# A change to a kernel

A Trainium2 kernel in raw Bass. Each change is traced through the code before it is run; then its result is given, and at the end why.

## The inputs

From the reference program:

~~~python
kernel_name = 'mk_vit_tower_d1_tok_img1024_r4_2a5c5e'
~~~

The reference program's inputs, by name, type and shape:

~~~text
x: float32 [64, 3, 96, 96]
L0_tok_W: float32 [768, 256]
L0_tok_b: float32 [256]
L0_tok_cls_token: float32 [1, 1, 256]
L0_tok_pos_emb: float32 [37, 256]
L0_attn_W0: float32 [256, 256]
L0_attn_Wkv: float32 [512, 256]
L0_attn_bkv: float32 [512]
L0_attn_eta: float32 []
L0_ffn_clip_x: float32 [1]
L0_ffn_clip_down: float32 [1]
L0_ffn_w_gate: float32 [704, 256]
L0_ffn_w_up: float32 [704, 256]
L0_ffn_w_down: float32 [256, 704]
~~~

## The kernel

This version passes the check below. Parts that the changes do not touch are left out, as marked.

~~~python
from contextlib import ExitStack
import numpy as np
import concourse.bass as bass
from concourse import mybir
F32 = mybir.dt.float32
F32R = mybir.dt.float32r
BF16 = mybir.dt.bfloat16
I8 = mybir.dt.int8
ALU = mybir.AluOpType
ACT = mybir.ActivationFunctionType
AX_X = mybir.AxisListType.X
AX_XY = mybir.AxisListType.XY
ABSMAX = bass.bass_isa.ReduceOp.absmax
P = 128
B = 64
D = 256
KD = D // P
FEAT = 16 * 16 * 3
KF = FEAT // P
STEPS = 37
NT = (STEPS - 1) // 2
I = 704
TAIL = I - (I // P) * P
MI = I // P + 1
NGU = 2 * I // P
TOK = 1 + NT * P
NC = 5
TC = TOK // NC
EPS = 1e-5
QMAX = 127.0
ERR_SCALE = 2.0 / (B * D)
assert TC * NC == TOK and TC <= 512 and 2 * I == NGU * P and TAIL == 64
def build(nc, x, w_tok, cls_rows, pos, w0t, wvt, bias_rows, factor_row, w_gu, w_down, eye, out):
    ctx = ExitStack()
    with ctx:
        def sb(name, shape, dt=F32):
            return ctx.enter_context(nc.sbuf_tensor(name, shape, dt))
        def bank(name, dt=F32, n=512):
            return ctx.enter_context(nc.psum_tensor(name, [P, n], dt))
        def sem(name):
            return ctx.enter_context(nc.semaphore(name))
# ... lines 42 to 44 left out
        ident = sb("ident", [P, P])
        identb = sb("identb", [P, P], BF16)
        ones = sb("ones", [P, P])
        u_sb = sb("u_sb", [P, KD, D])
        wv = sb("wv", [P, KD, D])
# ... lines 50 to 52 left out
        factors = sb("factors", [P, 3])
        etac, clipc = factors[:, 0:1], factors[:, 1:3]
        negbv = sb("negbv", [P, D])
        eps = sb("eps", [P, 1])
# ... lines 57 to 64 left out
        xp = sb("xp", [P, 2, KF, P])
        xp_hi = sb("xp_hi", [P, 2, KF, P], F32R)
        xp_lo = sb("xp_lo", [P, 2, KF, P], F32R)
# ... lines 68 to 81 left out
        x2t = sb("x2t", [P, KD, TOK])
        amax = sb("amax", [P, NT + 1])
        crow = sb("crow", [1, 11, D])
        c_in, c_pos, c_bv, c_h, c_xn, c_xc, c_err, c_hv, c_h2, c_xn2, c_out = (crow[:, n, :] for n in range(11))
        cstat = sb("cstat", [1, 24])
        cxt = sb("cxt", [P, KD])
# ... lines 88 to 113 left out
        p_u = [bank("p_u0"), bank("p_u1")]
        p_tok = bank("p_tok")
        p_r = bank("p_r")
        p_v = bank("p_v")
        p_t = bank("p_t")
        p_t2 = bank("p_t2")
        p_m = bank("p_m")
        t_ps = p_t[:, 0:2 * P].rearrange("p (k n) -> p k n", k=KD)
        t2_ps = p_t2[:, 0:2 * P].rearrange("p (k n) -> p k n", k=KD)
        wt_ps = p_t2[:, 2 * P:3 * P].bitcast(BF16).rearrange("p (k n) -> p k n", k=KD)
        g_ps = p_m[0:B, 0:B]
        xc_ps = p_m[:, B:B + 2 * B].rearrange("p (k n) -> p k n", k=KD)
        t1_ps = p_m[:, 3 * B:3 * B + 1]
        gu_bank = [(p_u[0], p_u[1]), (p_r, p_v), (p_t, p_m), (p_u[0], p_u[1]), (p_r, p_v), (p_tok, p_tok)]
        dn_bank = [p_t, p_v, p_t2]
        x_in = [sem("x_in0"), sem("x_in1")]
        wtok_in = [sem("wtok_in0"), sem("wtok_in1")]
        cls_in = sem("cls_in")
        factors_in = sem("factors_in")
        btok_in = sem("btok_in")
        bvb_in = sem("bvb_in")
        ident_in = sem("ident_in")
        negbv_ready = sem("negbv_ready")
        identb_ready = sem("identb_ready")
        wtok_hi_ready = sem("wtok_hi_ready")
        wtok_lo_ready = sem("wtok_lo_ready")
        xhi_ready = sem("xhi_ready")
        xlo_ready = sem("xlo_ready")
        pos_rest_in = sem("pos_rest_in")
        wv_in = sem("wv_in")
        pos_in = sem("pos_in")
        pos_head_in = sem("pos_head_in")
        ffn_in = sem("ffn_in")
        sig_done = sem("sig_done")
        consts = sem("consts")
        consts_dve = sem("consts_dve")
        u_ready = sem("u_ready")
        cls_dve = sem("cls_dve")
        cls_pe = sem("cls_pe")
        cls_act = sem("cls_act")
# ... lines 154 to 184 left out
        t2_done = sem("t2_done")
# ... lines 186 to 197 left out
        wt_ready = sem("wt_ready")
# ... lines 199 to 217 left out
        of_ready = sem("of_ready")
        out_done = sem("out_done")
        cout_all = sem("cout_all")
        cout_done = sem("cout_done")
        out_t = out.rearrange("b t e -> t b e")
        pos_t = pos[1:STEPS, :].rearrange("(j s) e -> s j e", s=2)
        LOOP = (2, 12)
        HEAD = 3
        NLOOP = (LOOP[1] - LOOP[0]) // 2
        assert LOOP[0] == 2 and LOOP[1] + 1 == NGU + 2 and LOOP[1] + 2 < NT - 2
        block = ctx.enter_context(nc.Block())
        @block.sync
        def _(sp):
            def load_x(j, slot):
                sp.dma_start(xp[:, slot], x[j]).then_inc(x_in[slot], 16)
            half = KF // 2
            load_x(0, 0)
            for k in range(0, KF, half):
                sp.dma_start(wtok[:, k:k + half], w_tok[:, k:k + half]).then_inc(wtok_in[k // half], 16)
            def load_pos(first, end, signal):
                for s in range(2):
                    sp.dma_start(posb[s * B:(s + 1) * B, first:end, :],
                                 pos_t[s:s + 1, first:end].to_broadcast([B, end - first, D])).then_inc(signal, 16)
            sp.dma_start(btok, bias_rows[0:1].to_broadcast([P, D])).then_inc(btok_in, 16)
            load_pos(0, 1, pos_in)
            sp.dma_start(wv[:], wvt).then_inc(wv_in, 16)
            sp.dma_start(w0[:], w0t).then_inc(wv_in, 16)
            sp.dma_start(ident[:], eye).then_inc(ident_in, 16)
            load_x(1, 1)
            sp.dma_start(bvb, bias_rows[1:2].to_broadcast([P, D])).then_inc(bvb_in, 16)
            load_pos(1, HEAD, pos_head_in)
            sp.wait_ge(xlo_ready, 1)
            load_x(2, 0)
            load_pos(HEAD, NT, pos_rest_in)
            sp.wait_ge(xlo_ready, 2)
            load_x(3, 1)
            sp.dma_start(wgu, w_gu).then_inc(ffn_in, 16)
            sp.dma_start(wdn, w_down).then_inc(ffn_in, 16)
            with sp.Fori(2, NT // 2) as n:
                for s in range(2):
                    sp.wait_ge(xlo_ready, 2 * n + s - 1)
                    load_x(2 * n + s, s)
            sp.wait_ge(cout_all, 1)
            sp.dma_start(out_t[0], c64[:]).then_inc(cout_done, 16)
            with sp.Fori(0, NT) as j:
                sp.wait_ge(of_ready, j + 1)
                sp.dma_start(out_t[bass.ds(2 * j + 1, 2)], h2[:, j, :]).then_inc(out_done, 16)
            sp.wait_ge(cout_done, 16)
            sp.wait_ge(out_done, 16 * NT)
        @block.tensor
        def _(pe):
            def tok(j, s, part):
                if part == 0:
                    pe.wait_ge(xlo_ready, j + 1)
                    if not (isinstance(j, int) and j < 1):
                        pe.wait_ge(h_ready, j)
                for k in range(part * KF // 2, (part + 1) * KF // 2):
                    pe.matmul(p_tok[:, 0:D], xp_hi[:, s, k, :], wtok_hi[:, k, :], start=(k == 0), stop=False)
                    pe.matmul(p_tok[:, 0:D], xp_hi[:, s, k, :], wtok_lo[:, k, :], start=False, stop=False)
                    mm = pe.matmul(p_tok[:, 0:D], xp_lo[:, s, k, :], wtok_hi[:, k, :], start=False, stop=(k == KF - 1))
                if part == 1:
                    mm.then_inc(tok_done, 1)
            def transpose1(j, s):
                pe.wait_ge(xn_ready, j + 1)
                for k in range(KD):
                    mm = pe.transpose(t_ps[:, k, :], xn[:, s, k * P:(k + 1) * P], ident[:])
                mm.then_inc(t_done, 1)
            def gram(j, s):
                pe.wait_ge(xt_ready, j + 1)
                if not (isinstance(j, int) and j < 1):
                    pe.wait_ge(xt2_ready, j)
                for k in range(KD):
                    mm = pe.matmul(g_ps, xt[:, s, k, 0:B], xt[:, s, k, B:P], start=(k == 0), stop=(k == KD - 1))
                mm.then_inc(g_done, 1)
            def correct(j, s):
                pe.wait_ge(ms_ready, j + 1)
                for k in range(KD):
                    pe.matmul(xc_ps[:, k, :], xn[0:B, s, k * P:(k + 1) * P], ms[:, s, B:P], start=True, stop=True)
                pe.matmul(t1_ps, ms[:, s, :], ones[0:B, 0:1], start=True, stop=True).then_inc(corr_done, 1)
            def value(j, s, k):
                if k == 0:
                    if not (isinstance(j, int) and j < 1):
                        pe.wait_ge(hv_ready, j)
                    else:
                        pe.wait_ge(cls_dve, 10)
                mm = pe.matmul(p_v[:, 0:D], xt[:, s, k, :], wv[:, k, :], start=(k == 0), stop=(k == KD - 1))
                if k == KD - 1:
                    mm.then_inc(v_done, 1)
            def error(j, s):
                pe.wait_ge(xt2_ready, j + 1)
                pe.wait_ge(ua_ready, j + 1)
                pe.wait_ge(ub_ready, j + 1)
                for k in range(KD):
                    mm = pe.matmul(p_r[:, 0:D], xt2[:, s, k, :], u_sb[:, k, :], start=(k == 0), stop=(k == KD - 1))
                mm.then_inc(r_done, 1)
            def update(j, s):
                pe.wait_ge(xc_ready, j + 1)
                pe.wait_ge(err_ready, j + 1)
                for k in range(KD):
                    mm = pe.matmul(p_u[k][:, 0:D], xc[:, s, k * P:(k + 1) * P], err[:, s, :],
                                   start=False, stop=False, skip_group_check=True)
                mm.then_inc(u_done, 1)
            def transpose2(j, s):
                pe.wait_ge(xn2_ready, j + 1)
                if isinstance(j, int) and j < 1:
                    pe.wait_ge(cls_dve, 16)
                else:
                    pe.wait_ge(x2t_ready, j)
                for k in range(KD):
                    mm = pe.transpose(t2_ps[:, k, :], xn2[:, s, k * P:(k + 1) * P], ident[:])
                mm.then_inc(t2_done, 1)
            def turn_gu(w, s):
                pe.wait_ge(wb_ready, w + 1)
                for k in range(KD):
                    mm = pe.transpose(wt_ps[:, k, :], wgub[:, s, k * P:(k + 1) * P], identb[:])
                mm.then_inc(wt_done, 1)
            def step(j, s):
                static = isinstance(j, int)
                error(j, s)
                if not static or j + 2 < NT:
                    tok(j + 2, s, 0)
                update(j, s)
                if not static or j + 1 < NT:
                    transpose1(j + 1, 1 - s)
                if not static or j + 2 < NT:
                    tok(j + 2, s, 1)
                if not static or j + 1 < NT:
                    gram(j + 1, 1 - s)
                    value(j + 1, 1 - s, 0)
                    correct(j + 1, 1 - s)
                    value(j + 1, 1 - s, 1)
                if not static or j > 0:
                    transpose2(j - 1, 1 - s)
                if not static or 2 <= j < NGU + 2:
                    turn_gu(j - 2, s)
            def keep_clock(n, bank):
                for _ in range(n):
                    pe.matmul(bank[:, 0:P], ones[:], ones[:], start=True, stop=True)
            def tok_part(x, w, ks, start=False, stop=False):
                for k in ks:
                    mm = pe.matmul(p_tok[:, 0:D], x[:, 0, k, :], w[:, k, :], start=start and k == ks[0],
                                   stop=stop and k == ks[-1])
                return mm
            pe.wait_ge(consts, 1)
            keep_clock(13, p_m)
            pe.wait_ge(cls_dve, 5)
            for k in range(KD):
                mm = pe.matmul(p_t[:, k:k + 1], c_xn[:, k * P:(k + 1) * P], ones[0:1, 0:1], start=True, stop=True)
            mm.then_inc(cls_pe, 1)
            low, high = range(0, KF // 2), range(KF // 2, KF)
            pe.wait_ge(xhi_ready, 1)
# ... lines 369 to 372 left out
            pe.wait_ge(wtok_hi_ready, 2)
            tok_part(xp_hi, wtok_hi, high)
            pe.wait_ge(xlo_ready, 1)
            tok_part(xp_lo, wtok_hi, range(KF))
            pe.wait_ge(wtok_lo_ready, 2)
            tok_part(xp_hi, wtok_lo, high, stop=True).then_inc(tok_done, 1)
            keep_clock(8, p_m)
            pe.wait_ge(ident_in, 16)
            pe.wait_ge(u_ready, 1)
            for k in range(KD):
                pe.matmul(p_u[k][:, 0:D], ident[:], u_sb[:, k, :], start=True, stop=True, skip_group_check=True)
            pe.wait_ge(cls_dve, 7)
            for k in range(KD):
                mm = pe.matmul(p_r[0:1, 0:D], cxt[:, k:k + 1], u_sb[:, k, :], start=(k == 0), stop=(k == KD - 1))
            mm.then_inc(cls_pe, 1)
            transpose1(0, 0)
            for k in range(KD):
                mm = pe.matmul(p_v[0:1, 0:D], cxt[:, k:k + 1], wv[:, k, :], start=(k == 0), stop=(k == KD - 1))
            mm.then_inc(cls_pe, 1)
            pe.wait_ge(cls_dve, 9)
            for k in range(KD):
                mm = pe.matmul(p_u[k][:, 0:D], c_xc[:, k * P:(k + 1) * P], c_err,
                               start=False, stop=False, skip_group_check=True)
            mm.then_inc(cls_pe, 1)
            gram(0, 0)
            tok(1, 1, 0)
            correct(0, 0)
            tok(1, 1, 1)
            value(0, 0, 0)
            value(0, 0, 1)
            step(0, 0)
            pe.wait_ge(cls_dve, 15)
            for k in range(KD):
                mm = pe.matmul(p_t2[:, k:k + 1], c_xn2[:, k * P:(k + 1) * P], ones[0:1, 0:1], start=True, stop=True)
            mm.then_inc(t2_done, 1)
            step(1, 1)
            pe.wait_ge(identb_ready, 1)
            with pe.Fori(1, 1 + NLOOP) as n:
                step(2 * n, 0)
                step(2 * n + 1, 1)
            for j in range(LOOP[1], NT):
                step(j, j % 2)
            pe.wait_ge(h_ready, NT)
            pe.wait_ge(wdnb_ready, 1)
# ... lines 417 to 425 left out
            pe.matmul(p_v[:, 0:D], ones[:], dscale[:].rearrange("p k n -> p (k n)"),
                      start=True, stop=True).then_inc(wdt_done, 1)
            def gate_up(c, m, first):
                if not first:
# ... lines 430 to 452 left out
            def down(t, s, first):
                pe.wait_ge(hq_ready, t + 1)
                if not first:
                    pe.wait_ge(od_ready, t - 2)
                for m in range(MI):
                    w = P if m < MI - 1 else TAIL
                    mm = pe.matmul(dn_bank[s][:, 0:D], hq[0:w, s, m, :], wdnt[0:w, m, :],
                                   start=(m == 0), stop=(m == MI - 1))
                mm.then_inc(dn_done, 1)
# ... lines 462 to 474 left out
        def _(act):
            def xt_copy(j, s):
                act.wait_ge(t_done, j + 1)
                act.activation(xt[:, s], t_ps, ACT.Copy)
                act.activation(xt2[:, s, :, 0:B], t_ps[:, :, 0:B], ACT.Copy).then_inc(xt_ready, 1)
            def std1(j, s):
                act.wait_ge(mv1_ready, j + 1)
                act.activation(sd1[:, s], mv1[:, s, 1:2], ACT.Sqrt, bias=eps[:]).then_inc(sd1_ready, 1)
            def std2(j, s):
                act.wait_ge(mv2_ready, j + 1)
                act.activation(sd2[:, s], mv2[:, s, 1:2], ACT.Sqrt, bias=eps[:]).then_inc(sd2_ready, 1)
            def u_copy(j):
                act.wait_ge(u_done, j + 1)
                act.activation(u_sb[:, 0, :], p_u[0][:, 0:D], ACT.Copy).then_inc(ua_ready, 1)
            def ms_copy(j, s):
                act.wait_ge(g_done, j + 1)
                act.activation(ms[:, s, B:P], g_ps, ACT.Identity, scale=negc[0:B, 0:1]).then_inc(ms_ready, 1)
            def x2t_copy(j, s):
                act.wait_ge(t2_done, j + 2)
                act.activation(x2t[:, :, bass.ds(j * P + 1, P)], t2_ps, ACT.Copy).then_inc(x2t_ready, 1)
            def x_hi(j, s):
                act.wait_ge(x_in[s], (j // 2 + 1) * 16 if isinstance(j, int) else (j - s) * 8 + 16)
                if not (isinstance(j, int) and j < 2):
                    act.wait_ge(tok_done, j - 1)
                act.activation(xp_hi[:, s], xp[:, s], ACT.Copy).then_inc(xhi_ready, 1)
            def quantise_gu(w, s):
                act.wait_ge(winv_ready, w + 1)
                act.activation(wgu8[:, s, :], wgu[:, w, :], ACT.Identity, scale=winv[:, bass.ds(w, 1)])\
                   .then_inc(w8_ready, 1)
                act.wait_ge(w8_ready, w + 1)
                act.activation(wgub[:, s, :], wgu8[:, s, :], ACT.Copy).then_inc(wb_ready, 1)
            def gu_copy(w):
                act.wait_ge(wt_done, w + 1)
                act.activation(wgut[:, :, bass.ds(w * P, P)], wt_ps, ACT.Copy).then_inc(wt_ready, 1)
            def step(j, s):
                static = isinstance(j, int)
                if not static or j > 1:
                    x2t_copy(j - 2, s)
                if not static or j + 3 < NT:
                    x_hi(j + 3, 1 - s)
                if not static or j > 0:
                    std2(j - 1, 1 - s)
                u_copy(j)
                if not static or j + 1 < NT:
                    xt_copy(j + 1, 1 - s)
                    ms_copy(j + 1, 1 - s)
                if not static or 2 <= j < NGU + 2:
                    quantise_gu(j - 2, s)
                if not static or j + 2 < NT:
                    std1(j + 2, s)
                if not static or 2 <= j < NGU + 2:
                    gu_copy(j - 2)
            act.wait_ge(factors_in, 16)
            act.activation(sig[:], clipc, ACT.Sigmoid).then_inc(sig_done, 1)
            act.preload_act_table(ACT.Sqrt)
            x_hi(0, 0)
            act.wait_ge(consts_dve, 1)
            act.wait_ge(cls_dve, 3)
            act.activation(cstat[:, 8:9], cstat[:, 7:8], ACT.Sqrt, bias=eps[0:1, :]).then_inc(cls_act, 1)
            half = KF // 2
            for k in range(2):
                act.wait_ge(wtok_in[k], 16)
                act.activation(wtok_hi[:, k * half:(k + 1) * half], wtok[:, k * half:(k + 1) * half], ACT.Copy)\
                   .then_inc(wtok_hi_ready, 1)
            act.wait_ge(consts, 1)
            act.wait_ge(consts_dve, 2)
            std1(0, 0)
            x_hi(1, 1)
            xt_copy(0, 0)
            act.wait_ge(cls_pe, 4)
            act.activation(u_sb[:, 0, :], p_u[0][:, 0:D], ACT.Copy).then_inc(ua_ready, 1)
            ms_copy(0, 0)
            std1(1, 1)
            x_hi(2, 0)
            step(0, 0)
            act.wait_ge(cls_dve, 13)
            act.activation(cstat[:, 18:19], cstat[:, 17:18], ACT.Sqrt, bias=eps[0:1, :]).then_inc(cls_act, 1)
            step(1, 1)
            with act.Fori(1, 1 + NLOOP) as n:
                step(2 * n, 0)
                step(2 * n + 1, 1)
            for j in range(LOOP[1], NT):
                step(j, j % 2)
            std2(NT - 1, 1)
            x2t_copy(NT - 2, 0)
            for k, src in enumerate((p_tok, p_r)):
                act.wait_ge(wdt_done, 1 + k)
                src = src[:, :].bitcast(BF16)
                act.activation(wdnt[:, 0:MI - 1, k * P:(k + 1) * P],
                               src[:, 0:(MI - 1) * P].rearrange("p (m n) -> p m n", n=P), ACT.Copy)
                act.activation(wdnt[0:TAIL, MI - 1, k * P:(k + 1) * P], src[0:TAIL, (MI - 1) * P:MI * P],
                               ACT.Copy).then_inc(wdt_ready, 1)
            x2t_copy(NT - 1, 1)
            act.wait_ge(wdt_done, 3)
            act.activation(drow[:], p_v[:, 0:D], ACT.Copy).then_inc(wdt_ready, 1)
            act.preload_act_table(ACT.Silu)
            act.wait_ge(xq8_ready, 1)
            act.activation(xq[:, :, 0:TC], xq8[:, :, 0:TC], ACT.Copy).then_inc(xq_ready, 1)
            def gate(c, m):
                w = P if m < MI - 1 else TAIL
                rows = m if m < MI - 1 else NGU - 1
                act.wait_ge(gate_done, MI * c + m + 1)
                if not isinstance(c, int):
                    act.wait_ge(ht_odd if m % 2 else ht_even, 3 * c + m // 2 - 2)
                act.activation(sg[0:w, m, :], gu_bank[m][0][0:w, 0:TC], ACT.Silu,
                               scale=gsc[0:w, rows:rows + 1]).then_inc(sg_ready, 1)
            def up(c, m):
                w = P if m < MI - 1 else TAIL
                if m < MI - 1:
                    act.wait_ge(up_done, (MI - 1) * c + m + 1)
                    src, scale = gu_bank[m][1][:, 0:TC], gsc[:, MI - 1 + m:MI + m]
                else:
                    src, scale = gu_bank[m][0][TAIL:P, 0:TC], gsc[TAIL:P, NGU - 1:NGU]
                act.activation(up_sb[0:w, m // 2, :], src, ACT.Identity, scale=scale).then_inc(up_ready, 1)
            def gate_up_chunk(c):
                for m in range(MI):
                    gate(c, m)
                    if m % 2:
                        up(c, m)
# ... lines 594 to 597 left out
            def hq_convert(t, s):
                act.wait_ge(hq8_ready, t + 1)
                if not isinstance(t, int):
                    act.wait_ge(dn_done, t - 2)
                act.activation(hq[:, s], hq8[:, s], ACT.Copy).then_inc(hq_ready, 1)
            hq_convert(1, 1)
            hq_convert(2, 2)
# ... lines 605 to 608 left out
        def _(pool):
            def pos_add(j):
                pool.tensor_tensor(posb[:, j, :], posb[:, j, :], btok, ALU.add).then_inc(pos_ready, 1)
            def hb_add(j, s):
                pool.wait_ge(h_ready, j + 1)
                if not (isinstance(j, int) and j < 2):
                    pool.wait_ge(hv_ready, j - 1)
                pool.tensor_tensor(hb[:, s, :], h[:, s, :], bvb, ALU.add).then_inc(hb_ready, 1)
            def xc_scale(j, s):
                pool.wait_ge(consts_dve, 2)
                pool.wait_ge(xn_ready, j + 1)
                if not (isinstance(j, int) and j < 2):
                    pool.wait_ge(u_done, j - 1)
                pool.tensor_scalar(xc[:, s, :], xn[:, s, :], negc[:, 0:1], 1.0, ALU.mult, ALU.mult).then_inc(xc_ready, 1)
            def x_lo(j, s):
                pool.wait_ge(xhi_ready, j + 1)
                pool.tensor_tensor(xp_lo[:, s], xp[:, s], xp_hi[:, s].bitcast(F32), ALU.subtract)\
                    .then_inc(xlo_ready, 1)
            def h2_add(j, s):
                pool.wait_ge(hv_ready, j + 1)
                pool.wait_ge(err_ready, j + 1)
                pool.tensor_tensor(h2[:, j, :], hv[:, s, :], err[:, s, :], ALU.add).then_inc(h2_ready, 1)
            def step(j, s):
                static = isinstance(j, int)
                if not static or j + 2 < NT:
                    pos_add(j + 2)
                h2_add(j, s)
                if not static or j + 3 < NT:
                    x_lo(j + 3, 1 - s)
                if not static or j + 2 < NT:
                    hb_add(j + 2, s)
                    xc_scale(j + 2, s)
            pool.dma_start(factors[:], factor_row.to_broadcast([P, 3])).then_inc(factors_in, 16)
            pool.dma_start(crow[:, 0:3, :], cls_rows).then_inc(cls_in, 16)
            pool.memset(ones[:], 1.0)
            pool.memset(ms[:], 0.0)
            pool.memset(amax[:, NT:NT + 1], 0.0)
            pool.memset(hmax[:], 0.0).then_inc(consts, 1)
            x_lo(0, 0)
            pool.wait_ge(btok_in, 16)
            pool.wait_ge(pos_in, 32)
            pos_add(0)
            pool.wait_ge(bvb_in, 16)
            hb_add(0, 0)
            pool.wait_ge(consts_dve, 2)
            xc_scale(0, 0)
            pool.wait_ge(pos_head_in, 32)
            pos_add(1)
            hb_add(1, 1)
            xc_scale(1, 1)
            x_lo(2, 0)
            step(0, 0)
            pool.wait_ge(pos_rest_in, 32)
            step(1, 1)
            with pool.Fori(1, 1 + NLOOP) as n:
                step(2 * n, 0)
                step(2 * n + 1, 1)
            for j in range(LOOP[1], NT):
                step(j, j % 2)
            pool.wait_ge(gmax_dve, 1)
            pool.partition_all_reduce(gall[:, 0:1], gmax[:, 0:1], P, ABSMAX).then_inc(gmax_all, 1)
            for c in range(1, NC):
# ... lines 671 to 673 left out
                pool.tensor_scalar(xq[:, :, bass.ts(c, TC)], xq8[:, :, bass.ts(c, TC)], 1.0, 1.0,
                                   ALU.mult, ALU.mult).then_inc(xq_ready, 1)
            def hidden_odd(c, i):
                w = P if i < MI // 2 - 1 else TAIL
                pool.wait_ge(up_ready, 3 * c + i + 1)
                pool.tensor_tensor(ht[0:w, 2 * i + 1, bass.ts(c, TC)], up_sb[0:w, i, :], sg[0:w, 2 * i + 1, :],
                                   ALU.mult).then_inc(ht_odd, 1)
            with pool.Fori(0, NC) as c:
                for i in range(MI // 2):
# ... lines 683 to 685 left out
            pool.wait_ge(cout_dve, 2)
            pool.partition_broadcast(c64[:], c_out, channels=B).then_inc(cout_all, 1)
            with pool.Fori(0, NT // 3) as n:
                for s in range(3):
# ... lines 690 to 693 left out
        def _(dve):
            def norm1_stats(j, s):
                dve.wait_ge(tok_done, j + 1)
                dve.wait_ge(pos_ready, j + 1)
                if not (isinstance(j, int) and j < 2):
                    dve.wait_ge(hb_ready, j - 1)
                dve.tensor_tensor(h[:, s, :], p_tok[:, 0:D], posb[:, j, :], ALU.add).then_inc(h_ready, 1)
                dve.wait_ge(h_ready, j + 1)
                dve.bn_stats(st1[:, s, :], h[:, s, :]).then_inc(bn1, 1)
                dve.wait_ge(bn1, 1)
                dve.wait_ge(bn1, j + 1)
                dve.bn_aggr(mv1[:, s, :], st1[:, s, :]).then_inc(mv1_ready, 1)
            def norm1(j, s):
                dve.wait_ge(sd1_ready, j + 1)
                dve.reciprocal(rs1[:, s], sd1[:, s]).then_inc(rs1_ready, 1)
                dve.wait_ge(rs1_ready, j + 1)
                if not (isinstance(j, int) and j < 2):
                    dve.wait_ge(xc_ready, j - 1)
                dve.tensor_scalar(xn[:, s, :], h[:, s, :], mv1[:, s, 0:1], rs1[:, s], ALU.subtract, ALU.mult)\
                   .then_inc(xn_ready, 1)
            def correction(j, s):
                dve.wait_ge(corr_done, j + 1)
                dve.tensor_scalar(t1[:, s], t1_ps, 1.0, None, ALU.add).then_inc(t1_ready, 1)
                dve.tensor_tensor(xt2[:, s, :, B:P], xc_ps, xt[:, s, :, B:P], ALU.add).then_inc(xt2_ready, 1)
            def error(j, s):
                dve.wait_ge(r_done, j + 1)
                dve.wait_ge(t1_ready, j + 1)
                if not (isinstance(j, int) and j < 2):
                    dve.wait_ge(h2_ready, j - 1)
                dve.scalar_tensor_tensor(err[:, s, :], negbv[:], t1[:, s], p_r[:, 0:D], ALU.mult, ALU.add)\
                   .then_inc(err_ready, 1)
            def value_add(j, s):
                dve.wait_ge(v_done, j + 1)
                dve.wait_ge(hb_ready, j + 1)
                dve.tensor_tensor(hv[:, s, :], p_v[:, 0:D], hb[:, s, :], ALU.add).then_inc(hv_ready, 1)
            def norm2_stats(j, s):
                dve.wait_ge(h2_ready, j + 1)
                dve.bn_stats(st2[:, s, :], h2[:, j, :]).then_inc(bn2, 1)
                dve.wait_ge(bn2, 1)
                dve.wait_ge(bn2, j + 1)
                dve.bn_aggr(mv2[:, s, :], st2[:, s, :]).then_inc(mv2_ready, 1)
            def norm2(j, s):
                dve.wait_ge(sd2_ready, j + 1)
                dve.reciprocal(rs2[:, s], sd2[:, s]).then_inc(rs2_ready, 1)
                dve.wait_ge(rs2_ready, j + 1)
                if not (isinstance(j, int) and j < 2):
                    dve.wait_ge(t2_done, j)
                dve.tensor_scalar(xn2[:, s, :], h2[:, j, :], mv2[:, s, 0:1], rs2[:, s], ALU.subtract, ALU.mult)\
                   .then_inc(xn2_ready, 1)
            def norm2_max(j, s):
                dve.wait_ge(xn2_ready, j + 1)
                dve.tensor_reduce(amax[:, bass.ds(j, 1)], xn2[:, s, :], AX_X, ALU.max,
                                  apply_absolute_value=True).then_inc(amax_ready, 1)
            def u_copy(j):
                dve.wait_ge(u_done, j + 1)
                dve.tensor_copy(u_sb[:, 1, :], p_u[1][:, 0:D]).then_inc(ub_ready, 1)
            def gu_max(w):
                dve.tensor_reduce(wmax[:, bass.ds(w, 1)], wgu[:, w, :], AX_X, ALU.max,
                                  apply_absolute_value=True).then_inc(wmax_ready, 1)
            def gu_scale(w):
                dve.wait_ge(wmax_ready, w + 1)
                dve.tensor_scalar(wsc[:, bass.ds(w, 1)], wmax[:, bass.ds(w, 1)], 1.0 / QMAX, None, ALU.mult)\
                   .then_inc(wsc_ready, 1)
            def gu_inverse(w):
                dve.wait_ge(wsc_ready, w + 1)
                dve.reciprocal(winv[:, bass.ds(w, 1)], wsc[:, bass.ds(w, 1)]).then_inc(winv_ready, 1)
            def step(j, s):
                static = isinstance(j, int)
                weights = not static or 2 <= j < NGU + 2
                if weights:
                    gu_max(j - 2)
                error(j, s)
                if weights:
                    gu_scale(j - 2)
                value_add(j, s)
                if weights:
                    gu_inverse(j - 2)
                if not static or j > 0:
                    norm2_stats(j - 1, 1 - s)
                u_copy(j)
                if not static or j > 0:
                    norm2(j - 1, 1 - s)
                if not static or j + 2 < NT:
                    norm1_stats(j + 2, s)
                if not static or j + 1 < NT:
                    correction(j + 1, 1 - s)
                if not static or j > 0:
                    norm2_max(j - 1, 1 - s)
                if not static or j + 2 < NT:
                    norm1(j + 2, s)
            def split_lo(lo, full, hi, ready):
                dve.tensor_tensor(lo, full, hi.bitcast(F32), ALU.subtract).then_inc(ready, 1)
            dve.memset(ht[TAIL:P, MI - 1, :], 0.0)
            dve.memset(eps[:], EPS).then_inc(consts_dve, 1)
            dve.wait_ge(factors_in, 16)
            dve.tensor_scalar(negc[:, 0:1], etac, -ERR_SCALE, None, ALU.mult)
            dve.tensor_scalar(negc[:, 1:2], etac, -ERR_SCALE * B, None, ALU.mult).then_inc(consts_dve, 1)
            dve.wait_ge(cls_in, 16)
            dve.tensor_tensor(c_h, c_in, c_pos, ALU.add).then_inc(cls_dve, 1)
            dve.wait_ge(cls_dve, 1)
            dve.bn_stats(cstat[:, 0:6], c_h).then_inc(cls_dve, 1)
            dve.wait_ge(cls_dve, 2)
            dve.bn_aggr(cstat[:, 6:8], cstat[:, 0:6]).then_inc(cls_dve, 1)
            dve.wait_ge(consts_dve, 2)
            dve.wait_ge(cls_act, 1)
            dve.reciprocal(cstat[:, 9:10], cstat[:, 8:9]).then_inc(cls_dve, 1)
            dve.wait_ge(cls_dve, 4)
            dve.tensor_scalar(c_xn, c_h, cstat[:, 6:7], cstat[:, 9:10], ALU.subtract, ALU.mult).then_inc(cls_dve, 1)
            dve.wait_ge(cls_dve, 5)
            dve.tensor_scalar(c_xc, c_xn, negc[0:1, 1:2], None, ALU.mult).then_inc(cls_dve, 1)
            half = KF // 2
            def wtok_split(k):
                dve.wait_ge(wtok_hi_ready, k + 1)
                part = slice(k * half, (k + 1) * half)
                split_lo(wtok_lo[:, part], wtok[:, part], wtok_hi[:, part], wtok_lo_ready)
            wtok_split(0)
            dve.wait_ge(cls_pe, 1)
            dve.tensor_copy(cxt[:], p_t[:, 0:KD]).then_inc(cls_dve, 1)
            wtok_split(1)
            dve.tensor_tensor(c_hv, c_h, c_bv, ALU.add).then_inc(cls_dve, 1)
            norm1_stats(0, 0)
            dve.wait_ge(wv_in, 32)
            dve.tensor_tensor(u_sb[:], w0[:], wv[:], ALU.subtract).then_inc(u_ready, 1)
            norm1(0, 0)
            dve.wait_ge(cls_pe, 2)
            dve.tensor_tensor(c_err, p_r[0:1, 0:D], c_bv, ALU.subtract).then_inc(cls_dve, 1)
            dve.wait_ge(xhi_ready, 2)
            dve.wait_ge(xlo_ready, 1)
            split_lo(xp_lo[:, 1], xp[:, 1], xp_hi[:, 1], xlo_ready)
            dve.wait_ge(cls_pe, 4)
            dve.tensor_copy(u_sb[:, 1, :], p_u[1][:, 0:D]).then_inc(ub_ready, 1)
            dve.wait_ge(cls_dve, 8)
            dve.tensor_tensor(c_h2, p_v[0:1, 0:D], c_hv, ALU.add).then_inc(cls_dve, 1)
            dve.wait_ge(bvb_in, 16)
            dve.tensor_scalar(negbv[:], bvb, -1.0, None, ALU.mult).then_inc(negbv_ready, 1)
            correction(0, 0)
            norm1_stats(1, 1)
            dve.wait_ge(cls_dve, 10)
            dve.tensor_tensor(c_out, c_h2, c_err, ALU.add).then_inc(cls_dve, 1)
            norm1(1, 1)
            dve.wait_ge(negbv_ready, 1)
            step(0, 0)
            dve.wait_ge(cls_dve, 11)
            dve.bn_stats(cstat[:, 10:16], c_out).then_inc(cls_dve, 1)
            dve.wait_ge(cls_dve, 12)
            dve.bn_aggr(cstat[:, 16:18], cstat[:, 10:16]).then_inc(cls_dve, 1)
            dve.wait_ge(ident_in, 16)
            dve.tensor_copy(identb[:], ident[:]).then_inc(identb_ready, 1)
            dve.wait_ge(cls_act, 2)
            dve.reciprocal(cstat[:, 19:20], cstat[:, 18:19]).then_inc(cls_dve, 1)
            dve.wait_ge(cls_dve, 14)
            dve.tensor_scalar(c_xn2, c_out, cstat[:, 16:17], cstat[:, 19:20], ALU.subtract, ALU.mult).then_inc(cls_dve, 1)
            dve.wait_ge(t2_done, 1)
            dve.tensor_copy(x2t[:, :, 0], p_t2[:, 0:KD]).then_inc(cls_dve, 1)
            dve.wait_ge(consts, 1)
            dve.tensor_reduce(amax[0:1, NT:NT + 1], c_xn2, AX_X, ALU.max,
                              apply_absolute_value=True).then_inc(cls_dve, 1)
            step(1, 1)
            dve.wait_ge(ffn_in, 32)
            with dve.Fori(1, 1 + NLOOP) as n:
                step(2 * n, 0)
                step(2 * n + 1, 1)
            step(LOOP[1], 0)
            step(LOOP[1] + 1, 1)
            dve.tensor_reduce(wmax[:, NGU:], wdn, AX_X, ALU.max, apply_absolute_value=True).then_inc(wscale, 1)
            step(LOOP[1] + 2, 0)
            dve.wait_ge(wscale, 1)
            dve.tensor_scalar(wsc[:, NGU:], wmax[:, NGU:], 1.0 / QMAX, None, ALU.mult).then_inc(wscale, 1)
            dve.wait_ge(wscale, 2)
            dve.reciprocal(winv[:, NGU:], wsc[:, NGU:]).then_inc(wscale, 1)
            dve.wait_ge(wscale, 3)
            for k in range(KD):
                dve.tensor_scalar(wdn8[:, k, :], wdn[:, k, :], winv[:, NGU + k:NGU + k + 1], None, ALU.mult)\
# ... lines 867 to 870 left out
            last.then_inc(wscale, 1)
            dve.wait_ge(wdn8_ready, 2)
            dve.tensor_copy(wdnb[:], wdn8[:]).then_inc(wdnb_ready, 1)
            step(NT - 2, 0)
            step(NT - 1, 1)
            norm2_stats(NT - 1, 1)
            norm2(NT - 1, 1)
            norm2_max(NT - 1, 1)
            dve.wait_ge(amax_ready, NT)
            dve.wait_ge(cls_dve, 17)
            dve.tensor_reduce(gmax[:, 0:1], amax[:], AX_X, ALU.max).then_inc(gmax_dve, 1)
            dve.wait_ge(gmax_all, 1)
            dve.wait_ge(sig_done, 1)
            dve.tensor_scalar(gmax[:, 1:2], gall[:, 0:1], sig[:, 0:1], 1.0 / QMAX, ALU.mult, ALU.mult)\
               .then_inc(gmax_dve, 1)
            dve.wait_ge(gmax_dve, 2)
            dve.reciprocal(gmax[:, 2:3], gmax[:, 1:2]).then_inc(gmax_dve, 1)
            dve.wait_ge(gmax_dve, 3)
            dve.wait_ge(x2t_ready, NT)
            for c in range(NC):
                dve.tensor_scalar(xq8[:, :, bass.ts(c, TC)], x2t[:, :, bass.ts(c, TC)], gmax[:, 2:3], None,
                                  ALU.mult).then_inc(xq8_ready, 1)
                if c == 0:
                    dve.tensor_scalar(gsc[:], wsc[:, 0:NGU], gmax[:, 1:2], None, ALU.mult).then_inc(gmax_dve, 1)
            def hidden_even(c, m):
                dve.wait_ge(sg_ready, MI * c + m + 1)
                dve.wait_ge(up_done, (MI - 1) * c + m + 1)
                dve.scalar_tensor_tensor(ht[:, m, bass.ts(c, TC)], gu_bank[m][1][:, 0:TC], gsc[:, MI - 1 + m:MI + m],
                                         sg[:, m, :], ALU.mult, ALU.mult).then_inc(ht_even, 1)
            def hidden_max(c, i):
                dve.wait_ge(ht_even, 3 * c + i + 1)
                dve.wait_ge(ht_odd, 3 * c + i + 1)
                dve.tensor_reduce(hmax[:, bass.ds(c, 1), i], ht[:, 2 * i:2 * i + 2, bass.ts(c, TC)], AX_XY, ALU.max,
                                  apply_absolute_value=True).then_inc(hmax_ready, 1)
            dve.wait_ge(gmax_dve, 4)
            hidden_even(0, 0)
# ... lines 907 to 918 left out
            dve.wait_ge(hmax_ready, NC * MI // 2)
            dve.tensor_reduce(gmax[:, 4:5], hmax[:].rearrange("p c m -> p (c m)"), AX_X, ALU.max).then_inc(gmax_dve, 1)
            dve.wait_ge(gmax_all, 2)
            dve.tensor_scalar(gmax[:, 5:6], gall[:, 1:2], sig[:, 1:2], 1.0 / QMAX, ALU.mult, ALU.mult)\
               .then_inc(gmax_dve, 1)
            dve.wait_ge(gmax_dve, 6)
            dve.reciprocal(gmax[:, 6:7], gmax[:, 5:6]).then_inc(gmax_dve, 1)
            dve.wait_ge(gmax_dve, 7)
            def hq_round(t, s):
                if not isinstance(t, int) or t > 2:
                    dve.wait_ge(hq_ready, t - 2)
                dve.tensor_scalar(hq8[:, s], ht[:, :, bass.ds(t * P + 1, P)], gmax[:, 6:7], None,
                                  ALU.mult).then_inc(hq8_ready, 1)
            def down_scale(t, s):
                if not isinstance(t, int) or t > 2:
                    dve.wait_ge(of_ready, t - 2)
                dve.wait_ge(dn_done, t + 1)
                dve.scalar_tensor_tensor(od[:, s, :], dn_bank[s][:, 0:D], gmax[:, 5:6], drow[:],
                                         ALU.mult, ALU.mult).then_inc(od_ready, 1)
            hq_round(0, 0)
            dve.wait_ge(hq8_ready, 1)
            dve.tensor_copy(hq[:, 0], hq8[:, 0]).then_inc(hq_ready, 1)
            hq_round(1, 1)
            hq_round(2, 2)
            dve.tensor_scalar(cq8[:], ht[:, :, 0], gmax[:, 6:7], None, ALU.mult).then_inc(cq8_ready, 1)
            dve.wait_ge(cq8_ready, 1)
            dve.tensor_copy(cq[:], cq8[:]).then_inc(cq_ready, 1)
# ... lines 946 to 950 left out
            dve.wait_ge(cout_dve, 1)
            dve.tensor_tensor(c_out, c_xc, c_out, ALU.add).then_inc(cout_dve, 1)
            for t in range(3, 6):
                hq_round(t, t % 3)
# ... lines 955 to 961 left out
def kernel(**inputs):
# ... lines 963 to 967 left out
    def chunks(w):
        return w.reshape(-1, P, w.shape[1]).transpose(1, 0, 2)
# ... lines 970 to 986 left out
    aps = {name: nc.dram_tensor(name, v.shape, mybir.dt.from_np(v.dtype), kind="ExternalInput").ap()
           for name, v in arrays.items()}
    aps["out"] = nc.dram_tensor("out", (B, STEPS, D), F32, kind="ExternalOutput").ap()
# ... lines 990 to 993 left out
~~~

## The check

Each version is built for the chip and then run in the instruction-level simulator with its race detector on. The run must end, and the outputs must be finite and agree with the reference within bounds. A version can fail by a data race, a semaphore race, a deadlock, NaN or inf, wrong values, a read of memory that it has not written, or a refusal by the build. The simulator fills memory that was never written with NaN and refuses most reads of bytes that still belong to an earlier tile.

## Change 1, to the kernel above

~~~diff
--- before.py
+++ after.py
@@ -121,6 +121,7 @@
         t_ps = p_t[:, 0:2 * P].rearrange("p (k n) -> p k n", k=KD)
         t2_ps = p_t2[:, 0:2 * P].rearrange("p (k n) -> p k n", k=KD)
         wt_ps = p_t2[:, 2 * P:3 * P].bitcast(BF16).rearrange("p (k n) -> p k n", k=KD)
+        c2_ps = p_t2[:, 2 * P:2 * P + KD]
         g_ps = p_m[0:B, 0:B]
         xc_ps = p_m[:, B:B + 2 * B].rearrange("p (k n) -> p k n", k=KD)
         t1_ps = p_m[:, 3 * B:3 * B + 1]
@@ -224,6 +225,7 @@
         LOOP = (2, 12)
         HEAD = 3
         NLOOP = (LOOP[1] - LOOP[0]) // 2
+        CLS_TILE = LOOP[1]
         assert LOOP[0] == 2 and LOOP[1] + 1 == NGU + 2 and LOOP[1] + 2 < NT - 2
         block = ctx.enter_context(nc.Block())
         @block.sync
@@ -319,10 +321,13 @@
                 mm.then_inc(u_done, 1)
             def transpose2(j, s):
                 pe.wait_ge(xn2_ready, j + 1)
-                if isinstance(j, int) and j < 1:
-                    pe.wait_ge(cls_dve, 16)
-                else:
+                if not (isinstance(j, int) and j < 1):
                     pe.wait_ge(x2t_ready, j)
+                if isinstance(j, int) and j == CLS_TILE:
+                    pe.wait_ge(cls_dve, 15)
+                    pe.wait_ge(wt_ready, NGU)
+                    for k in range(KD):
+                        pe.matmul(c2_ps[:, k:k + 1], c_xn2[:, k * P:(k + 1) * P], ones[0:1, 0:1], start=True, stop=True)
                 for k in range(KD):
                     mm = pe.transpose(t2_ps[:, k, :], xn2[:, s, k * P:(k + 1) * P], ident[:])
                 mm.then_inc(t2_done, 1)
@@ -379,32 +384,28 @@
             keep_clock(8, p_m)
             pe.wait_ge(ident_in, 16)
             pe.wait_ge(u_ready, 1)
-            for k in range(KD):
-                pe.matmul(p_u[k][:, 0:D], ident[:], u_sb[:, k, :], start=True, stop=True, skip_group_check=True)
             pe.wait_ge(cls_dve, 7)
             for k in range(KD):
                 mm = pe.matmul(p_r[0:1, 0:D], cxt[:, k:k + 1], u_sb[:, k, :], start=(k == 0), stop=(k == KD - 1))
             mm.then_inc(cls_pe, 1)
+            for k in range(KD):
+                pe.matmul(p_u[k][:, 0:D], ident[:], u_sb[:, k, :], start=True, stop=True, skip_group_check=True)
             transpose1(0, 0)
-            for k in range(KD):
-                mm = pe.matmul(p_v[0:1, 0:D], cxt[:, k:k + 1], wv[:, k, :], start=(k == 0), stop=(k == KD - 1))
-            mm.then_inc(cls_pe, 1)
             pe.wait_ge(cls_dve, 9)
             for k in range(KD):
                 mm = pe.matmul(p_u[k][:, 0:D], c_xc[:, k * P:(k + 1) * P], c_err,
                                start=False, stop=False, skip_group_check=True)
             mm.then_inc(cls_pe, 1)
             gram(0, 0)
+            for k in range(KD):
+                mm = pe.matmul(p_v[0:1, 0:D], cxt[:, k:k + 1], wv[:, k, :], start=(k == 0), stop=(k == KD - 1))
+            mm.then_inc(cls_pe, 1)
             tok(1, 1, 0)
             correct(0, 0)
             tok(1, 1, 1)
             value(0, 0, 0)
             value(0, 0, 1)
             step(0, 0)
-            pe.wait_ge(cls_dve, 15)
-            for k in range(KD):
-                mm = pe.matmul(p_t2[:, k:k + 1], c_xn2[:, k * P:(k + 1) * P], ones[0:1, 0:1], start=True, stop=True)
-            mm.then_inc(t2_done, 1)
             step(1, 1)
             pe.wait_ge(identb_ready, 1)
             with pe.Fori(1, 1 + NLOOP) as n:
@@ -490,7 +491,9 @@
                 act.wait_ge(g_done, j + 1)
                 act.activation(ms[:, s, B:P], g_ps, ACT.Identity, scale=negc[0:B, 0:1]).then_inc(ms_ready, 1)
             def x2t_copy(j, s):
-                act.wait_ge(t2_done, j + 2)
+                act.wait_ge(t2_done, j + 1)
+                if isinstance(j, int) and j == CLS_TILE:
+                    act.activation(x2t[:, :, 0], c2_ps, ACT.Copy)
                 act.activation(x2t[:, :, bass.ds(j * P + 1, P)], t2_ps, ACT.Copy).then_inc(x2t_ready, 1)
             def x_hi(j, s):
                 act.wait_ge(x_in[s], (j // 2 + 1) * 16 if isinstance(j, int) else (j - s) * 8 + 16)
@@ -524,6 +527,8 @@
                     std1(j + 2, s)
                 if not static or 2 <= j < NGU + 2:
                     gu_copy(j - 2)
+            act.dma_start(factors[:], factor_row.to_broadcast([P, 3])).then_inc(factors_in, 16)
+            act.dma_start(crow[:, 0:3, :], cls_rows).then_inc(cls_in, 16)
             act.wait_ge(factors_in, 16)
             act.activation(sig[:], clipc, ACT.Sigmoid).then_inc(sig_done, 1)
             act.preload_act_table(ACT.Sqrt)
@@ -541,20 +546,21 @@
             std1(0, 0)
             x_hi(1, 1)
             xt_copy(0, 0)
-            act.wait_ge(cls_pe, 4)
+            act.wait_ge(cls_pe, 3)
             act.activation(u_sb[:, 0, :], p_u[0][:, 0:D], ACT.Copy).then_inc(ua_ready, 1)
             ms_copy(0, 0)
+            x_hi(2, 0)
             std1(1, 1)
-            x_hi(2, 0)
             step(0, 0)
-            act.wait_ge(cls_dve, 13)
-            act.activation(cstat[:, 18:19], cstat[:, 17:18], ACT.Sqrt, bias=eps[0:1, :]).then_inc(cls_act, 1)
             step(1, 1)
             with act.Fori(1, 1 + NLOOP) as n:
                 step(2 * n, 0)
                 step(2 * n + 1, 1)
             for j in range(LOOP[1], NT):
                 step(j, j % 2)
+                if j == LOOP[1]:
+                    act.wait_ge(cls_dve, 13)
+                    act.activation(cstat[:, 18:19], cstat[:, 17:18], ACT.Sqrt, bias=eps[0:1, :]).then_inc(cls_act, 1)
             std2(NT - 1, 1)
             x2t_copy(NT - 2, 0)
             for k, src in enumerate((p_tok, p_r)):
@@ -638,8 +644,6 @@
                 if not static or j + 2 < NT:
                     hb_add(j + 2, s)
                     xc_scale(j + 2, s)
-            pool.dma_start(factors[:], factor_row.to_broadcast([P, 3])).then_inc(factors_in, 16)
-            pool.dma_start(crow[:, 0:3, :], cls_rows).then_inc(cls_in, 16)
             pool.memset(ones[:], 1.0)
             pool.memset(ms[:], 0.0)
             pool.memset(amax[:, NT:NT + 1], 0.0)
@@ -648,15 +652,14 @@
             pool.wait_ge(btok_in, 16)
             pool.wait_ge(pos_in, 32)
             pos_add(0)
+            pool.wait_ge(pos_head_in, 32)
+            pos_add(1)
+            xc_scale(0, 0)
             pool.wait_ge(bvb_in, 16)
             hb_add(0, 0)
-            pool.wait_ge(consts_dve, 2)
-            xc_scale(0, 0)
-            pool.wait_ge(pos_head_in, 32)
-            pos_add(1)
+            x_lo(2, 0)
             hb_add(1, 1)
             xc_scale(1, 1)
-            x_lo(2, 0)
             step(0, 0)
             pool.wait_ge(pos_rest_in, 32)
             step(1, 1)
@@ -811,18 +814,19 @@
             dve.tensor_copy(cxt[:], p_t[:, 0:KD]).then_inc(cls_dve, 1)
             wtok_split(1)
             dve.tensor_tensor(c_hv, c_h, c_bv, ALU.add).then_inc(cls_dve, 1)
-            norm1_stats(0, 0)
             dve.wait_ge(wv_in, 32)
             dve.tensor_tensor(u_sb[:], w0[:], wv[:], ALU.subtract).then_inc(u_ready, 1)
+            norm1_stats(0, 0)
             norm1(0, 0)
             dve.wait_ge(cls_pe, 2)
             dve.tensor_tensor(c_err, p_r[0:1, 0:D], c_bv, ALU.subtract).then_inc(cls_dve, 1)
             dve.wait_ge(xhi_ready, 2)
             dve.wait_ge(xlo_ready, 1)
             split_lo(xp_lo[:, 1], xp[:, 1], xp_hi[:, 1], xlo_ready)
-            dve.wait_ge(cls_pe, 4)
+            dve.wait_ge(cls_pe, 3)
             dve.tensor_copy(u_sb[:, 1, :], p_u[1][:, 0:D]).then_inc(ub_ready, 1)
             dve.wait_ge(cls_dve, 8)
+            dve.wait_ge(cls_pe, 4)
             dve.tensor_tensor(c_h2, p_v[0:1, 0:D], c_hv, ALU.add).then_inc(cls_dve, 1)
             dve.wait_ge(bvb_in, 16)
             dve.tensor_scalar(negbv[:], bvb, -1.0, None, ALU.mult).then_inc(negbv_ready, 1)
@@ -833,27 +837,26 @@
             norm1(1, 1)
             dve.wait_ge(negbv_ready, 1)
             step(0, 0)
-            dve.wait_ge(cls_dve, 11)
-            dve.bn_stats(cstat[:, 10:16], c_out).then_inc(cls_dve, 1)
-            dve.wait_ge(cls_dve, 12)
-            dve.bn_aggr(cstat[:, 16:18], cstat[:, 10:16]).then_inc(cls_dve, 1)
             dve.wait_ge(ident_in, 16)
             dve.tensor_copy(identb[:], ident[:]).then_inc(identb_ready, 1)
-            dve.wait_ge(cls_act, 2)
-            dve.reciprocal(cstat[:, 19:20], cstat[:, 18:19]).then_inc(cls_dve, 1)
-            dve.wait_ge(cls_dve, 14)
-            dve.tensor_scalar(c_xn2, c_out, cstat[:, 16:17], cstat[:, 19:20], ALU.subtract, ALU.mult).then_inc(cls_dve, 1)
-            dve.wait_ge(t2_done, 1)
-            dve.tensor_copy(x2t[:, :, 0], p_t2[:, 0:KD]).then_inc(cls_dve, 1)
-            dve.wait_ge(consts, 1)
-            dve.tensor_reduce(amax[0:1, NT:NT + 1], c_xn2, AX_X, ALU.max,
-                              apply_absolute_value=True).then_inc(cls_dve, 1)
             step(1, 1)
             dve.wait_ge(ffn_in, 32)
             with dve.Fori(1, 1 + NLOOP) as n:
                 step(2 * n, 0)
                 step(2 * n + 1, 1)
+            dve.wait_ge(cls_dve, 11)
+            dve.bn_stats(cstat[:, 10:16], c_out).then_inc(cls_dve, 1)
+            dve.wait_ge(cls_dve, 12)
+            dve.bn_aggr(cstat[:, 16:18], cstat[:, 10:16]).then_inc(cls_dve, 1)
             step(LOOP[1], 0)
+            dve.wait_ge(cls_act, 2)
+            dve.reciprocal(cstat[:, 19:20], cstat[:, 18:19]).then_inc(cls_dve, 1)
+            dve.wait_ge(cls_dve, 14)
+            dve.tensor_scalar(c_xn2, c_out, cstat[:, 16:17], cstat[:, 19:20], ALU.subtract, ALU.mult).then_inc(cls_dve, 1)
+            dve.wait_ge(consts, 1)
+            dve.wait_ge(cls_dve, 15)
+            dve.tensor_reduce(amax[0:1, NT:NT + 1], c_xn2, AX_X, ALU.max,
+                              apply_absolute_value=True).then_inc(cls_dve, 1)
             step(LOOP[1] + 1, 1)
             dve.tensor_reduce(wmax[:, NGU:], wdn, AX_X, ALU.max, apply_absolute_value=True).then_inc(wscale, 1)
             step(LOOP[1] + 2, 0)
@@ -877,7 +880,7 @@
             norm2(NT - 1, 1)
             norm2_max(NT - 1, 1)
             dve.wait_ge(amax_ready, NT)
-            dve.wait_ge(cls_dve, 17)
+            dve.wait_ge(cls_dve, 16)
             dve.tensor_reduce(gmax[:, 0:1], amax[:], AX_X, ALU.max).then_inc(gmax_dve, 1)
             dve.wait_ge(gmax_all, 1)
             dve.wait_ge(sig_done, 1)
~~~

### Trace

**Step 1: the hunks in order.**
1. Adds `c2_ps = p_t2[:, 256:258]`, which shares bytes with `wt_ps`.
2. Adds `CLS_TILE = 12`.
3. `transpose2`: the `cls_dve >= 16` wait goes. At j = 12 two class matmuls are added behind `cls_dve >= 15` and `wt_ready >= 11`.
4. PE prologue: the class `p_r` product now precedes the identity load of `p_u`. The class `p_v` product follows `gram(0, 0)`. The class transpose with its `t2_done` increment is removed.
5. `x2t_copy`: the `t2_done` threshold is j + 1, and column 0 is copied from `c2_ps` at j = 12.
6. ACT issues the `factors` and `crow` DMAs.
7. ACT: `cls_pe >= 3` replaces 4, `x_hi(2, 0)` moves ahead of `std1(1, 1)`, and the class Sqrt follows step 12.
8. Pool: the DMAs are removed. New order: `pos_add(0)`, `pos_add(1)`, `xc_scale(0)`, `hb_add(0)`, `x_lo(2, 0)`, `hb_add(1)`, `xc_scale(1)`.
9. DVE: `u_sb` comes before `norm1_stats(0, 0)`, and the `cls_pe` waits are 3 and then 4.
10. DVE: the class norm moves around step 12, and the `x2t` column 0 copy is dropped.
11. The final wait becomes `cls_dve >= 16`.

**Step 2: are the `cls_dve` numbers right?** In order: c_h 1, bn_stats 2, bn_aggr 3, reciprocal 4, c_xn 5, c_xc 6, cxt 7, c_hv 8, c_err 9, c_h2 10, c_out 11, bn_stats 12, bn_aggr 13, reciprocal 14, c_xn2 15, amax 16. `dve.wait_ge(cls_dve, 16)` matches the last one.

**Step 3: does `cls_pe` still name the right product?** The increments are cxt source 1, `p_r` 2, `p_u` 3, `p_v` 4. Both `u_sb` overwrites wait for 3. That follows the `p_r` product and the identity matmuls, the only earlier PE readers of `u_sb`. The `p_v` product reads `cxt` and `wv`. `c_h2` waits for 4, and `value(0, 0, 0)` waits for `cls_dve >= 10`. `p_u` gets its `start=True` write before the `start=False` add. These orders hold.

**Step 4: `t2_done` without the class increment.** `transpose2(j)` now yields j + 1, as `x2t_copy(j)` expects. `norm2(j)` still waits for j, which now means `transpose2(j - 1)`. Could that block? For j up to 16, `norm2(j)` runs in DVE step j + 1, after `error(j + 1)` waited for `r_done >= j + 2`. PE issues that product after its step j, which contains `transpose2(j - 1)`. For j = 2, `transpose2(1)` is in PE step 2. For j = 17, `transpose2(16)` is in PE step 17. It is stricter than needed, without a cycle.

**Step 5: the class work at tile 12.** NT = 18, NGU = 11, and steps 12 to 17 are static. PE step 13 calls `transpose2(12)`. Its `wt_ready >= 11` is met by `gu_copy(10)` in ACT step 12. `cls_dve >= 15` needs `cls_act >= 2`, which ACT gives after its step 12. That step needs DVE work up to `norm1_stats(14)` and `norm2(11)` and PE step 12, all before DVE blocks on `cls_act`. No cycle is present. `x2t_ready >= 12` and `wt_ready >= 11` put ACT's earlier reads of bank `p_t2` before the new matmuls.

**Step 6: who writes and reads `c2_ps`?** PE writes it before the transposes that raise `t2_done` to 13. The Trainium skill's TensorE page says MATMULs complete in program order. ACT step 14 waits for 13 and copies [P, 2] from PSUM to `x2t[:, :, 0]`. The later activation raises `x2t_ready`. The skill describes ScalarE's queue as strict FIFO, and DVE waits for `x2t_ready >= 18` before `xq8`. The bytes are written before the first read.

**Step 7: the moved DMAs.** `factors` and `crow` are still signalled on `factors_in` and `cls_in`, each by one DMA of 16. A plain broadcast load from ACT is legal, and no earlier ACT instruction waits on it.

**Step 8: does Pool's earlier `x_lo(2, 0)` keep the count in `xlo_ready`?** This semaphore has two incrementing engines in the prologue. Pool's `x_lo(0, 0)` gives 1, and DVE's `split_lo(xp_lo[:, 1], ..., xlo_ready)` should give 2. Pool's `x_lo(2, 0)` should give 3. DVE waits for `xlo_ready >= 1`, so 1 and 2 are ordered. What orders 2 before 3?

Before the change, Pool ran `hb_add(1, 1)` first, with `h_ready >= 2`. That needs `tok_done >= 2`, and `tok(1, 1, 0)` needs `xlo_ready >= 2`. ACT gave a second chain: `std1(1, 1)` stood before `x_hi(2, 0)` and waits for `mv1_ready >= 2`. Both chains contained DVE's increment.

After the change, `x_lo(2, 0)` on Pool follows `pos_add(1)`, `xc_scale(0, 0)` (`xn_ready >= 1`) and `hb_add(0, 0)` (`h_ready >= 1`). These come from DVE instructions before the split. Its own wait is `xhi_ready >= 3`.

**Step 9: does `xhi_ready >= 3` bring DVE's split with it?** It comes from ACT's `x_hi(2, 0)`, which waits for `x_in[0] >= 32` and `tok_done >= 1`. The load `load_x(2, 0)` waits for `xlo_ready >= 1`. Ahead of it on ACT are `xt_copy(0, 0)`, the `u_sb` copy with `cls_pe >= 3`, and `ms_copy(0, 0)` with `g_done >= 1`. PE's third `cls_pe` needs `cls_dve >= 9`, which is `c_err`. DVE issues the split after `c_err`. `gram(0, 0)` needs only `xt_ready >= 1`. No edge comes from the split's completion, nor from any later DVE instruction such as `ub_ready` or c_h2.

So the DVE increment and the Pool increment of `xlo_ready` are unordered. If Pool's lands first, the value is 2 with `xp_lo[:, 1]` unfinished. Two waits can be met that way: PE's `pe.wait_ge(xlo_ready, j + 1)` with j = 1, and SP's `sp.wait_ge(xlo_ready, 2)`. PE could read `xp_lo[:, 1]` early, and SP could overwrite `xp[:, 1]` under the split.

**Step 10: would timing hide it?** The split handles 768 fp32 elements and starts right after `c_err`. The Pool path passes through PE, ACT copies, `x_hi(2, 0)` and a slower Pool subtraction. The intended order is the likely one in time, so values would probably be right. The ambiguity of the wait remains, and the race detector is on.

**Step 11: the remaining reorders.** `xc_scale(0, 0)` carries its own `consts_dve` wait. `norm1_stats(0, 0)` after `u_sb` only delays. `x_hi(2, 0)` still waits for `tok_done >= 1` before it reuses slot 0. No hang appears.

**Step 12: weighing.** The class relocation closes in its counts and its bank order. The one open place is `xlo_ready`: the wait for 2 can be met by DVE's split or by Pool's `x_lo(2, 0)`. The data hazards on `xp_lo[:, 1]` and `xp[:, 1]` follow only from that wait being met by the wrong increment. The forecast is a semaphore race, reported in the prologue.

Verdict before the run: it fails with a semaphore race (chance of passing: 9 in 100).

### Result

The version failed with a semaphore race.

~~~text
SemaphoreRace: Pool (I-1256) increments semaphore 114:xlo_ready from 2 to 3 and is not ordered after SP (I-70)'s wait for it >= 2, which can be met by DVE (I-1554) (incremented it to 2) and also by this update: on hardware the wait may pass after either.
~~~

## Trying a fix

Steps 8 and 9 found this fault: Pool's I-1256 is `x_lo(2, 0)`, raising `xlo_ready` from 2 to 3; DVE's I-1554 is the split that should give 2; SP's I-70 is `sp.wait_ge(xlo_ready, 2)`. Pool needs an edge from the split's completion.

~~~diff
--- before.py
+++ after.py
@@ -658,4 +658,5 @@
             pool.wait_ge(bvb_in, 16)
             hb_add(0, 0)
+            pool.wait_ge(xlo_ready, 2)
             x_lo(2, 0)
             hb_add(1, 1)
~~~

Before Pool's third increment only its own first and DVE's split can raise `xlo_ready`, so the new wait names the split and orders 3 after 2 for SP and PE alike. The split needs `pos_add(0)`, `x_lo(0, 0)` and class work, all independent of the later Pool instructions, so no cycle appears. The early place of `x_lo(2, 0)` stays. The remaining risk is a second fault in the relocated class work, whose counts and bank order hold in the printed code. Chance of passing: 88 in 100.

The patched version passed the check.

The run confirms the cure in the simulator; the patched version was not run on a chip. The forecast's "Pool's third increment" is wrong: `x_lo(2, 0)` is Pool's second, the third of `xlo_ready`. The patch gives up any overlap of `x_lo(2, 0)` with DVE's split, whose data it does not need. Placing `x_lo(2, 0)` back behind `hb_add(1, 1)` would also order it, undoing that move.

## Why change 1 failed

An increment that a `>=` wait did not count, and by which that wait can also be met, must be ordered after that wait or after the increments it counted. The simulator's message names the missing order after the wait; step 9 shows that the order after the split is missing too. Before the change `hb_add(1, 1)` on Pool and `std1(1, 1)` on ACT supplied the second kind of order.

A chip could be harmed: if Pool were first, `load_x(3, 1)` could overwrite `xp[:, 1]` under the split. The code leaves that open; not run, and likely rare in time.

The trace in hindsight. The forecast was right. Steps 8 and 9 decided it, and both hold: step 8 found two lost chains, and step 9 followed `xhi_ready >= 3` back to a point before the split. The SP wait that step 9 listed is the one in the message; the PE wait it listed is likely exposed too, though the message does not name it. Step 10's timing is a guess, but the printed order agrees with it. The patched version keeps the relocated class work of steps 2 to 6, so its pass settles those doubts for the simulator only.

To carry over. When instructions are reordered and one semaphore is incremented by more than one engine, take each wait and each increment that it does not count, and look for a path to that increment from the wait or from the increments that the wait counted; a moved neighbour such as `hb_add(1, 1)` or `std1(1, 1)` may have carried that path.
